# A change to a kernel

A Trainium2 kernel in raw Bass. Each change is traced through the code before it is run; then its result is given, and at the end why.

## The inputs

From the reference program:

~~~python
kernel_name = 'mk_prb_d2_jaxref_r4_50a30c'
~~~

The reference program's inputs, by name, type and shape:

~~~text
L0_attn_x: float32 [1, 4096, 256]
L0_attn_w_qkv: float32 [768, 256]
L0_attn_w_out: float32 [256, 256]
L0_attn_b_out: float32 [256]
L0_attn_proj: float32 [8, 32, 128]
L0_ffn_weight: float32 [256, 256]
L0_ffn_bias: float32 [256]
L1_attn_Wq: float32 [256, 256]
L1_attn_bq: float32 [256]
L1_attn_Wk: float32 [256, 256]
L1_attn_bk: float32 [256]
L1_attn_Wv: float32 [256, 256]
L1_attn_bv: float32 [256]
L1_attn_Wo: float32 [256, 256]
L1_attn_bo: float32 [256]
L1_attn_W1: float32 [256, 1024]
L1_attn_b1: float32 [1024]
L1_attn_W2: float32 [1024, 256]
L1_attn_b2: float32 [256]
L1_attn_g1: float32 [256]
L1_attn_beta1: float32 [256]
L1_attn_g2: float32 [256]
L1_attn_beta2: float32 [256]
L1_ffn_Wfc_s: float32 [256, 1024]
L1_ffn_bfc_s: float32 [1024]
L1_ffn_Wproj_s: float32 [1024, 256]
L1_ffn_bproj_s: float32 [256]
L1_ffn_Wr: float32 [256, 8]
L1_ffn_Wfc: float32 [8, 256, 1024]
L1_ffn_bfc: float32 [8, 1024]
L1_ffn_Wproj: float32 [8, 1024, 256]
L1_ffn_bproj: float32 [8, 256]
~~~

## The kernel

This version passes the check below. Parts that the changes do not touch are left out, as marked.

~~~python
from contextlib import ExitStack
import concourse.bass as bass
from concourse import mybir
f32 = mybir.dt.float32
bf16 = mybir.dt.bfloat16
u32 = mybir.dt.uint32
ALU = mybir.AluOpType
ACT = mybir.ActivationFunctionType
AX = mybir.AxisListType
P = 128
N_TOK = 4096
D = 256
DC = D // P
BLK = 512
NB = N_TOK // BLK
TPB = BLK // P
EPS = 1e-5
H0, HD0, F0 = 8, 32, 128
WIN = 32
# ... lines 20 to 25 left out
Q_PART = (0, 0, 1, 1, 0, 2)
# ... lines 27 to 30 left out
HID = 1024
HC = HID // P
NE = 8
NT = N_TOK // P
TOPK = 2
ET = 256
ESUB = ET // P
NTILE = (N_TOK * TOPK + NE * (ET - 1)) // ET
SLOTS = NTILE * ET
EBUF = 3
def semaphores(nc, ctx, phase, names):
    return {n: ctx.enter_context(nc.semaphore(f"{phase}_{n}")) for n in names.split()}
class Chain:
    def __init__(self, eng, sem):
        self.eng, self.sem, self.base, self.n = eng, sem, 0, 0
    def step(self, ins):
        self.n += 1
        ins.then_inc(self.sem, 1)
        self.eng.wait_ge(self.sem, self.base + self.n)
    def mark(self, ins):
        self.n += 1
        ins.then_inc(self.sem, 1)
def wait_alone(eng, sem, value, spare):
    eng.wait_ge(sem, value)
    eng.sem_inc(spare, 1)
def start_at_one(eng, *sems):
    for s in sems:
        eng.sem_inc(s, 1)
def bcast(ap, n):
    return ap.unsqueeze(len(ap.shape)).to_broadcast(list(ap.shape) + [n])
BANKS = 4
# ... lines 62 to 65 left out
def front(nc, io, scr, LG):
    with ExitStack() as ctx:
        def sb(name, shape, dt=f32):
            return ctx.enter_context(nc.sbuf_tensor("f_" + name, shape, dt))
        S = semaphores(nc, ctx, "f", "x_load x2_load tab_load wq_load pj_load wr_load w_load ident_ok consts pchain zero_ok "
                 "p_fill p_drain x_fill x_drain f_fill f_drain w_fill w_drain b_fill b_drain g_fill g_drain c_fill c_drain "
                 "wd_fill wd_drain chain0 chain1 chain2 chainf chainw rstd0_in rstd0_out rstd1_in rstd1_out rstd2_out pool1 "
                 "xn_ready xd_ready feat xb_ready den_ready xn1_ready z_ready rot_ready hi_ready r1_ready mid_ready lo_ready "
                 "wq_ready bias_ok store_t store_p store_v store_r store_x store_z spare")
        ident = sb("ident", [P, P])
        winmask = sb("winmask", [P, P])
        ones32 = sb("ones32", [P, HD0])
        mhalf = sb("mhalf", [P, TPB])
# ... lines 79 to 111 left out
        attT = sb("attT", [P, DC, BLK])
        X2 = sb("X2", [P, TPB, D])
        XN1 = sb("XN1", [P, TPB, D])
        Z = sb("Z", [P, TPB, D])
        xn1T = sb("xn1T", [P, DC, BLK])
        zT = sb("zT", [P, DC, BLK])
# ... lines 118 to 135 left out
        W = ctx.enter_context(nc.psum_tensor("f_W", [P, 2, BLK], f32))
        G = ctx.enter_context(nc.psum_tensor("f_G", [P, 2, BLK], f32))
# ... lines 138 to 146 left out
        block = ctx.enter_context(nc.Block())
        @block.sync
        def _(sp):
            def rows(t, i):
                return t[bass.ds(i * BLK, BLK), :].rearrange("(t p) c -> p t c", p=P)
# ... lines 152 to 212 left out
        def _(pool):
# ... lines 214 to 228 left out
            c.step(G_.affine_select(out=wv3, in_=wv3, compare_op=ALU.is_ge, fill=0.0,
                                    base=WIN - 1, pattern=[[WIN, P // WIN], [0, WIN]], channel_multiplier=-1))
# ... lines 231 to 260 left out
                        G_.tensor_tensor(bias0[:, 0, :], bias0[:, 0, :], bias0[:, 1, :], ALU.add).then_inc(S["bias_ok"], 1)
# ... lines 262 to 277 left out
        def _(act):
            A = nc.scalar
# ... lines 280 to 286 left out
            for it in range(ROUNDS):
# ... lines 288 to 303 left out
                if b is not None:
                    act.wait_ge(S["rstd2_out"], 2 * b + 2)
                    at_least(act, S["store_x"], b * 16)
                    for t in range(TPB):
                        A.activation(XN1[:, t, :], X2[:, t, :], ACT.Identity, bias=mr1[:, t:t + 1],
                                     scale=rstd1[:, t:t + 1]).then_inc(S["xn1_ready"], 1)
# ... lines 310 to 330 left out
                if b is not None:
# ... lines 332 to 337 left out
                    for k in range(DC):
                        act.wait_ge(S["b_fill"], b * NB_ + DC + k + 1)
                        A.activation(zT[:, k, :], G[:, k, :], ACT.Identity,
                                     bias=be1c[:, k:k + 1], scale=g1c[:, k:k + 1]).then_inc(S["b_drain"], 1)
# ... lines 342 to 346 left out
        def _(dve):
# ... lines 348 to 368 left out
                wait_alone(dve, c.sem, c.base + c.n, S["spare"])
# ... lines 370 to 427 left out
            def turn(d, m):
                dve.wait_ge(S["c_fill"], d * NC + m + 1)
                if m == 0:
                    dve.wait_ge(S["tab_load"], 16 * (d + 1))
                    at_least(dve, S["lo_ready"], d * 4)
                n, odd = m // 2, m % 2
                bank = G[:, m % 2, :]
                to = rs if odd else rc
                V.scalar_tensor_tensor(to[:, 2 * n, :], bank, bqk[:, m:m + 1], tab[:, odd, :], ALU.add, ALU.mult)
                V.scalar_tensor_tensor(to[:, 2 * n + 1, :], bank, bqk[:, m:m + 1], tab[:, 1 - odd, :],
                                       ALU.add, ALU.mult).then_inc(S["c_drain"], 1)
# ... lines 439 to 447 left out
            for it in range(ROUNDS):
# ... lines 449 to 470 left out
                if p is not None:
                    quantise(p)
                    if it == 0:
                        dve.wait_ge(S["wr_load"], 16)
                        dve.wait_ge(S["xd_ready"], 1)
                        w1 = wraw[:].rearrange("p c n -> p (c n)")
# ... lines 477 to 485 left out
        def _(pe):
            T = nc.tensor
            def transposes(bank, src, k):
                for t in range(TPB):
                    last = T.transpose(bank[:, t * P:(t + 1) * P], src[:, t, k * P:(k + 1) * P], ident[:])
                return last
# ... lines 492 to 660 left out
    def dram(name, shape, dt=f32):
# ... lines 662 to 668 left out
ROUTE_STEPS = (1, 2, 4, 8, 16)
def route(nc, io, LG, share, slot, owner):
    with ExitStack() as ctx:
        def sb(name, shape, dt=f32):
            return ctx.enter_context(nc.sbuf_tensor("r_" + name, shape, dt))
        S = semaphores(nc, ctx, "r", "tri_ok pchain both_ok counted chain num_load gate_in gate_out")
# ... lines 675 to 690 left out
        ps = ctx.enter_context(nc.psum_tensor("r_ps", [P, 2, BLK], f32))
        block = ctx.enter_context(nc.Block())
        flat = lambda t: t[:].rearrange("p t e -> p (t e)")
        @block.sync
        def _(sp):
            sp.dma_start(flat(idxkey), io["idxkey"].partition_broadcast(P)).then_inc(S["num_load"], 16)
            sp.dma_start(flat(num), io["tilenum"].partition_broadcast(P)).then_inc(S["num_load"], 16)
        @block.scalar
        def _(act):
            act.wait_ge(S["gate_in"], 1)
            nc.scalar.activation(gt[1][:], gt[0][:], ACT.Exp).then_inc(S["gate_out"], 1)
        @block.gpsimd
        def _(pool):
            nc.gpsimd.memset(tri[:], 1.0).then_inc(S["pchain"], 1)
            pool.wait_ge(S["pchain"], 1)
            nc.gpsimd.affine_select(out=tri[:], in_=tri[:], compare_op=ALU.is_gt, fill=0.0, base=0,
                                    pattern=[[1, P]], channel_multiplier=-1).then_inc(S["tri_ok"], 1)
            nc.gpsimd.memset(ones[:], 1.0).then_inc(S["tri_ok"], 1)
        @block.tensor
        def _(pe):
            pe.wait_ge(S["tri_ok"], 2)
            pe.wait_ge(S["both_ok"], 1)
            nc.tensor.matmul(ps[:, 0, 0:NT * NE], tri[:], flat(both), start=True, stop=True).then_inc(S["counted"], 1)
            nc.tensor.matmul(ps[:, 1, 0:NT * NE], ones[:], flat(both), start=True, stop=True).then_inc(S["counted"], 1)
        @block.vector
        def _(dve):
# ... lines 717 to 747 left out
            spare = run[1 - len(ROUTE_STEPS) % 2]
# ... lines 749 to 782 left out
SOFT_SCALE = float(HD1) ** -0.5
# ... lines 784 to 787 left out
def attention(nc, io, scr, slot):
    with ExitStack() as ctx:
        def sb(name, shape, dt=f32):
            return ctx.enter_context(nc.sbuf_tensor("a_" + name, shape, dt))
        def pb(name, shape, dt=f32):
            return ctx.enter_context(nc.psum_tensor("a_" + name, shape, dt))
        S = semaphores(nc, ctx, "a", "first load0 load1 ones_ok ident_ok pchain chain qk_done exp_done av_done o_copied "
                 "mp_full mp_free negmax_ready negmaxT_copied negmax_load "
                 "normed att_store row_load0 row_load1 row_store0 row_store1 spare")
        load = (S["load0"], S["load1"])
        LOADS = (NB + 1) * len(Q_PART) + 1
# ... lines 799 to 820 left out
        block = ctx.enter_context(nc.Block())
        @block.gpsimd
        def _(pool):
# ... lines 824 to 829 left out
            nc.gpsimd.affine_select(out=identf[:], in_=identf[:], compare_op=ALU.not_equal, fill=1.0,
                                    base=0, pattern=[[-1, P]], channel_multiplier=1).then_inc(S["pchain"], 1)
            pool.wait_ge(S["pchain"], 3)
            nc.gpsimd.tensor_copy(identb[:], identf[:]).then_inc(S["ident_ok"], 1)
# ... lines 834 to 848 left out
        def _(sp):
# ... lines 850 to 864 left out
            def load_group(G):
                early = S["first"] if G == 0 else load[G % 2]
# ... lines 867 to 900 left out
        def _(pe):
            T = nc.tensor
            def room(e):
                pe.wait_ge(S["mp_free"], e + 1)
# ... lines 905 to 911 left out
            def negmax_transpose(e, slot, n):
                room(e)
                wait_alone(pe, S["negmax_ready"], n + 1, S["spare"])
                T.transpose(negT_ps(slot), negparts[:].rearrange("p r c -> p (r c)"), identb[:]).then_inc(S["mp_full"], 1)
# ... lines 916 to 921 left out
            def score(n, j, b, c):
                u, h = c // HG, c % HG
                pe.wait_ge(S["exp_done"], n * CHUNKS + freed_by(c) + 1 + EXPS)
                T.matmul(ST[:, bank_of(c), :], KS[j][:, h, u * P:(u + 1) * P],
                         QS[j][:, bass.ds((b * HG + h) * BLK, BLK)], start=True, stop=True).then_inc(S["qk_done"], 1)
# ... lines 927 to 967 left out
            pe.wait_ge(S["ident_ok"], 1)
# ... lines 969 to 973 left out
            pe.wait_ge(load[0], (LOADS - FIRST) * 16)
# ... lines 975 to 977 left out
            for G in range(NG):
# ... lines 979 to 981 left out
                if not last:
                    pe.wait_ge(load[1 - j], (LOADS * ((G + 1) // 2 + 1) - (0 if G % 2 == 0 else FIRST)) * 16)
# ... lines 984 to 988 left out
        def _(act):
            act.sem_inc(S["exp_done"], EXPS)
            act.sem_inc(S["av_done"], KT)
            act.sem_inc(S["o_copied"], 1)
            def exp(n, c):
# ... lines 994 to 999 left out
                nc.scalar.activation(PT[:, c % RING, :], ST[:, bank_of(c), :], ACT.Exp,
                                     scale=SOFT_SCALE).then_inc(S["exp_done"], 1)
            def one_block(n, more):
# ... lines 1003 to 1009 left out
                nc.scalar.copy(OS[:], OT[:]).then_inc(S["o_copied"], 1)
# ... lines 1011 to 1016 left out
        def _(dve):
# ... lines 1018 to 1020 left out
            dve.sem_inc(S["mp_free"], 2)
            def maximum(e, slot, x):
                dve.wait_ge(S["mp_full"], e + 1)
                V.reduce_max(MX[:, x:x + 1], MP[:, slot, :, :].rearrange("p a n -> p (a n)"), AX.X).then_inc(S["mp_free"], 1)
# ... lines 1025 to 1030 left out
            def spread(n, e, slot, after):
# ... lines 1032 to 1034 left out
                V.tensor_copy(negT[:], negT_ps(slot)).then_inc(S["negmaxT_copied"], 1)
                dve.wait_ge(S["negmaxT_copied"], n + 1)
                dve.sem_inc(S["mp_free"], 1)
            def normalise(n, e, slot):
                dve.wait_ge(S["mp_full"], e + 1)
                o4 = MP[:, slot, 0, :].rearrange("p (t h e) -> p t h e", t=TPB, h=HG)
                c.step(V.reciprocal(rd[:], o4[:, :, :, HD1]))
                dve.wait_ge(S["att_store"], n * 16 + 1)
                V.tensor_tensor(AO[:].rearrange("p t (h e) -> p t h e", h=HG), o4[:, :, :, 0:HD1],
                                bcast(rd[:], HD1), ALU.mult).then_inc(S["normed"], 1)
                dve.wait_ge(S["normed"], n + 1 + 1)
                dve.sem_inc(S["mp_free"], 1)
            def one_block(n, more1, more2):
                c.base, c.n, k = FIRST + n * STEPS, 0, 0
# ... lines 1049 to 1058 left out
                            k += 1
                        if x == 2 * TURN_OUT:
                            normalise(n, first + k, (HEAD_EVENTS + k) % 2)
                            k += 1
                        if x == 2 * TURN_MAX and more1:
                            spread(n + 1, first + k, (HEAD_EVENTS + k) % 2, True)
                            k += 1
            for x in range(PAIRS):
                maximum(x, x % 2, x)
            shifts(0, PAIRS - 1)
            spread(0, PAIRS, PAIRS % 2, False)
            for x in range(LEAD):
                maximum(PAIRS + 1 + x, (PAIRS + 1 + x) % 2, x)
            assert c.n == FIRST
            with dve.Fori(0, NG * NB - 2) as n:
                one_block(n, True, True)
                assert c.n == STEPS
            n = NG * NB - 2
            one_block(n, True, False)
            one_block(n + 1, False, False)
# ... lines 1079 to 1267 stand in the diff
        S = semaphores(nc, ctx, "e", "load0 load1 load2 ident_ok pchain turned rows_ready up_done hid_ready "
                 "down_done y_ready store0 store1 store2 spare")
        load = (S["load0"], S["load1"], S["load2"])
        store = (S["store0"], S["store1"], S["store2"])
        ident = sb("ident", [P, P])
        WF = [sb(f"WF{j}", [P, DC, HID]) for j in range(EBUF)]
        WP = [sb(f"WP{j}", [P, HC, D]) for j in range(EBUF)]
        BF = [sb(f"BF{j}", [P, HC]) for j in range(EBUF)]
        BP = [sb(f"BP{j}", [P, D]) for j in range(EBUF)]
        XS = [sb(f"XS{j}", [P, ESUB, D]) for j in range(EBUF)]
        xT = [sb(f"xT{j}", [P, DC, ET]) for j in range(EBUF)]
        hT = [sb(f"hT{j}", [P, HC, ET]) for j in range(EBUF)]
        Y = [sb(f"Y{j}", [P, ESUB, D]) for j in range(EBUF)]
        UPB = 4
        UP = ctx.enter_context(nc.psum_tensor("e_up", [P, UPB, BLK], f32))
        DN = ctx.enter_context(nc.psum_tensor("e_dn", [P, ESUB, BLK], f32))
        TP = ctx.enter_context(nc.psum_tensor("e_tp", [P, BLK], f32))
        LOADS = 5
        ROUNDS = NTILE // EBUF
        assert ROUNDS * EBUF == NTILE
        block = ctx.enter_context(nc.Block())
        @block.gpsimd
        def _(pool):
            nc.gpsimd.memset(ident[:], 0.0).then_inc(S["pchain"], 1)
# ... lines 1292 to 1297 stand in the diff
            def fetch(j, n):
                e = sp.value_load(owner[0:1, bass.ds(n, 1)], min_val=0, max_val=NE - 1)
                one = bass.ds(e, 1)
                sp.dma_start(XS[j][:], scr["xs"][bass.ds(n * ET, ET), :].rearrange(
                    "(t p) c -> p t c", p=P)).then_inc(load[j], 16)
                sp.dma_start(WF[j][:], io["Wfc"][one, :, :].rearrange("o (c p) n -> p (o c) n", p=P)).then_inc(load[j], 16)
                sp.dma_start(BF[j][:], io["bfc"][:, one, :].rearrange("p o c -> p (o c)")).then_inc(load[j], 16)
                sp.dma_start(WP[j][:], io["Wproj"][one, :, :].rearrange("o (c p) n -> p (o c) n", p=P)).then_inc(load[j], 16)
                sp.dma_start(BP[j][:], io["bproj"][one, :].rearrange("o n -> (o n)").partition_broadcast(P)).then_inc(load[j], 16)
            def put(j, n):
                sp.dma_start(scr["ys"][bass.ds(n * ET, ET), :].rearrange("(t p) c -> p t c", p=P),
                             Y[j][:]).then_inc(store[j], 16)
            for j in range(EBUF):
                fetch(j, j)
            with sp.Fori(0, ROUNDS - 1) as g:
                for j in range(EBUF):
                    n = g * EBUF + j
                    sp.wait_ge(S["y_ready"], (n + 1) * ESUB + 1)
                    put(j, n)
                    fetch(j, n + EBUF)
            for j in range(EBUF):
                n = (ROUNDS - 1) * EBUF + j
                sp.wait_ge(S["y_ready"], (n + 1) * ESUB + 1)
                put(j, n)
            for j in range(EBUF):
                sp.wait_ge(store[j], ROUNDS * 16 + 1)
        @block.tensor
        def _(pe):
            T = nc.tensor
            def turn(j, n):
                pe.wait_ge(S["rows_ready"], n + 1)
                for t in range(ESUB):
                    for k in range(DC):
                        last = T.transpose(TP[:, k * ET + t * P:k * ET + (t + 1) * P], XS[j][:, t, k * P:(k + 1) * P], ident[:])
                last.then_inc(S["turned"], 1)
            def up(j, n, m):
                u = n * HC + m
                pe.wait_ge(S["hid_ready"], u + 1)
                for k in range(DC):
                    last = T.matmul(UP[:, m % UPB, 0:ET], WF[j][:, k, m * P:(m + 1) * P], xT[j][:, k, :],
                                    start=k == 0, stop=k == DC - 1)
                last.then_inc(S["up_done"], 1)
            def down(j, n, m):
                pe.wait_ge(S["hid_ready"], n * HC + m + 1 + UPB)
                for t in range(ESUB):
                    if m == 0:
                        pe.wait_ge(S["y_ready"], n * ESUB + 1)
                    last = T.matmul(DN[:, t, 0:D], hT[j][:, m, t * P:(t + 1) * P], WP[j][:, m, :],
                                    start=m == 0, stop=m == HC - 1)
                    if m == HC - 1:
                        last.then_inc(S["down_done"], 1)
# ... lines 1349 to 1359 left out
            pe.wait_ge(S["ident_ok"], 1)
            pe.wait_ge(load[0], LOADS * 16)
            turn(0, 0)
            pe.wait_ge(S["rows_ready"], 2)
            up(0, 0, 0)
            with pe.Fori(0, ROUNDS - 1) as g:
                for j in range(EBUF):
                    nxt = (j + 1) % EBUF
                    tile(j, g * EBUF + j, (load[nxt], (g + 1 + (j + 1) // EBUF) * LOADS * 16, nxt))
            for j in range(EBUF):
                n = (ROUNDS - 1) * EBUF + j
                tile(j, n, (load[j + 1], ROUNDS * LOADS * 16, j + 1) if j + 1 < EBUF else None)
        @block.scalar
        def _(act):
            act.sem_inc(S["hid_ready"], UPB)
            with act.Fori(0, ROUNDS) as g:
                for j in range(EBUF):
                    act.wait_ge(load[j], (g + 1) * LOADS * 16)
                    for m in range(HC):
                        act.wait_ge(S["up_done"], (g * EBUF + j) * HC + m + 1)
                        nc.scalar.activation(hT[j][:, m, :], UP[:, m % UPB, 0:ET], ACT.Gelu_apprx_tanh,
                                             bias=BF[j][:, m:m + 1]).then_inc(S["hid_ready"], 1)
        @block.vector
        def _(dve):
            V = nc.vector
            dve.sem_inc(S["rows_ready"], 1)
            def spread(j, n):
                dve.wait_ge(S["turned"], n + 1)
                V.tensor_copy(xT[j][:].rearrange("p c n -> p (c n)"), TP[:]).then_inc(S["rows_ready"], 1)
            def finish(j, n, g):
                for t in range(ESUB):
                    dve.wait_ge(S["down_done"], n * ESUB + t + 1)
                    if t == 0:
                        dve.wait_ge(store[j], g * 16 + 1)
                    V.tensor_tensor(Y[j][:, t, :], DN[:, t, 0:D], BP[j][:], ALU.add).then_inc(S["y_ready"], 1)
            spread(0, 0)
            with dve.Fori(0, ROUNDS - 1) as g:
                for j in range(EBUF):
                    spread((j + 1) % EBUF, g * EBUF + j + 1)
                    finish(j, g * EBUF + j, g)
            for j in range(EBUF):
                n = (ROUNDS - 1) * EBUF + j
# ... lines 1402 to 1489 stand in the diff
        share = ctx.enter_context(nc.sbuf_tensor("g_share", [P, TOPK, NT], f32))
        slot = ctx.enter_context(nc.sbuf_tensor("g_slot", [P, TOPK, NT], u32))
        owner = ctx.enter_context(nc.sbuf_tensor("g_owner", [P, NTILE], u32))
        with nc.sbuf_tensor("g_logits", [P, NT, NE], f32) as LG:
# ... lines 1494 to 1501 stand in the diff
    from concourse.bass_utils import run_bass_kernel_spmd
    nc = bacc.Bacc("TRN2", target_bir_lowering=False, num_devices=1)
    arrays = layouts({name: np.asarray(a) for name, a in inputs.items()})
    io = {name: nc.dram_tensor(name, a.shape, mybir.dt.from_np(a.dtype), kind="ExternalInput").ap()
          for name, a in arrays.items()}
    io["out"] = nc.dram_tensor("out", (N_TOK, D), f32, kind="ExternalOutput").ap()
    program(nc, io)
    result = run_bass_kernel_spmd(nc, [arrays], core_ids=[0])
    return result.results[0]["out"].reshape(1, N_TOK, D)
~~~

## The check

Each version is built for the chip and then run in the instruction-level simulator with its race detector on. The run must end, and the outputs must be finite and agree with the reference within bounds. A version can fail by a data race, a semaphore race, a deadlock, NaN or inf, wrong values, a read of memory that it has not written, or a refusal by the build. The simulator fills memory that was never written with NaN and refuses most reads of bytes that still belong to an earlier tile.

## Change 1, to the kernel above

~~~diff
--- before.py
+++ after.py
@@ -1079,189 +1079,7 @@
             e = HEAD_EVENTS + (n + 1) * EVENTS - LEAD + 1
             c.base, c.n = FIRST + (n + 1) * STEPS + 1, 0
             normalise(n + 2, e, e % 2)
-FF_A_USES = 12
-FF_D_USES = 4
-FF_CHAIN = 12
-def tail(nc, io, scr, slot, share):
-    with ExitStack() as ctx:
-        acc = ctx.enter_context(nc.sbuf_tensor("t_acc", [P, NB * TPB, D], f32))
-        xT = ctx.enter_context(nc.sbuf_tensor("t_xT", [P, DC, N_TOK], f32))
-        YG = ctx.enter_context(nc.sbuf_tensor("t_YG", [P, NT, TOPK, D], f32))
-        xT_load = ctx.enter_context(nc.semaphore("t_xT_load"))
-        y_load = ctx.enter_context(nc.semaphore("t_y_load"))
-        feed_forward(nc, io, scr, acc, xT, YG, slot, xT_load, y_load)
-        shared_expert(nc, io, acc, xT, YG, share, xT_load, y_load)
-def feed_forward(nc, io, scr, acc, xT, YG, slot, xT_load, y_load):
-    with ExitStack() as ctx:
-        def sb(name, shape, dt=f32):
-            return ctx.enter_context(nc.sbuf_tensor("p_" + name, shape, dt))
-        S = semaphores(nc, ctx, "p", "w_load in_load pchain chain ident_ok a_filled a_drained d_filled d_drained "
-                 "rstd_in rstd_out z_ready acc_done spare")
-        wo = sb("wo", [P, DC, D])
-        w1 = sb("w1", [P, DC, HID])
-        w2 = sb("w2", [P, HC, D])
-        b1c = sb("b1c", [P, HC])
-        g2c = sb("g2c", [P, DC])
-        be2c = sb("be2c", [P, DC])
-        bob = sb("bob", [P, D])
-        b2b = sb("b2b", [P, D])
-        ident = sb("ident", [P, P])
-        mhalf = sb("mhalf", [P, TPB])
-        ATT = sb("ATT", [P, TPB, D])
-        XN1 = sb("XN1", [P, TPB, D])
-        RES = sb("RES", [P, TPB, D])
-        Y = sb("Y", [P, TPB, D])
-        attT = sb("attT", [P, DC, BLK])
-        zT = sb("zT", [P, DC, BLK])
-        hT = sb("hT", [P, HC, BLK])
-        st = sb("st", [P, TPB, 6])
-        mv = sb("mv", [P, TPB, 2])
-        ve = sb("ve", [P, TPB])
-        rstd = sb("rstd", [P, TPB])
-        ps = ctx.enter_context(nc.psum_tensor("p_ps", [P, 2 * BANKS, BLK], f32))
-        def abank(u):
-            return ps[:, u % BANKS, :]
-        def dbank(u):
-            return ps[:, BANKS + u % BANKS, :]
-        A_ATT, A_Z, A_H = 0, DC, 2 * DC
-        D_WO, D_W2 = 0, 2
-        weights = (
-            (wo[:], io["Wo"].rearrange("(c p) n -> p c n", p=P)),
-            (w1[:], io["W1"].rearrange("(c p) n -> p c n", p=P)),
-            (w2[:], io["W2"].rearrange("(c p) n -> p c n", p=P)),
-            (b1c[:], io["b1c"]), (g2c[:], io["g2c"]), (be2c[:], io["be2c"]),
-            (bob[:], io["bo"].partition_broadcast(P)), (b2b[:], io["b2"].partition_broadcast(P)),
-        )
-        block = ctx.enter_context(nc.Block())
-        @block.sync
-        def _(sp):
-            start_at_one(sp, S["acc_done"])
-            def rows(t, i):
-                return t[bass.ds(i * BLK, BLK), :].rearrange("(t p) c -> p t c", p=P)
-            for dst, src in weights:
-                sp.dma_start(dst, src).then_inc(S["w_load"], 16)
-            with sp.Fori(0, NB) as i:
-                sp.wait_ge(S["acc_done"], i * TPB + 1)
-                sp.dma_start(ATT[:], rows(scr["att"], i)).then_inc(S["in_load"], 16)
-                sp.dma_start(XN1[:], rows(scr["xn1"], i)).then_inc(S["in_load"], 16)
-                sp.dma_start(RES[:], rows(scr["resid"], i)).then_inc(S["in_load"], 16)
-            sp.dma_start(xT[:], scr["xn1T"].rearrange("(c p) n -> p c n", p=P)).then_inc(xT_load, 16)
-        @block.gpsimd
-        def _(pool):
-            nc.gpsimd.memset(ident[:], 0.0).then_inc(S["pchain"], 1)
-            pool.wait_ge(S["pchain"], 1)
-            nc.gpsimd.affine_select(out=ident[:], in_=ident[:], compare_op=ALU.not_equal, fill=1.0,
-                                    base=0, pattern=[[-1, P]], channel_multiplier=1).then_inc(S["ident_ok"], 1)
-            nc.gpsimd.memset(mhalf[:], -0.5).then_inc(S["pchain"], 1)
-            pool.wait_ge(S["pchain"], 2)
-            with pool.Fori(0, NB) as i:
-                pool.wait_ge(S["rstd_in"], i + 1)
-                nc.gpsimd.tensor_tensor(rstd[:], ve[:], mhalf[:], ALU.pow).then_inc(S["rstd_out"], 1)
-            for t in range(NT):
-                for k in range(TOPK):
-                    nc.gpsimd.indirect_dma_start(
-                        out=YG[:, t, k, :], out_offset=None, in_=scr["ys"],
-                        in_offset=bass.IndirectOffsetOnAxis(ap=slot[:, k, t:t + 1], axis=0)).then_inc(y_load, 16)
-        @block.scalar
-        def _(act):
-            act.sem_inc(S["a_drained"], BANKS)
-            act.wait_ge(S["w_load"], 16 * len(weights))
-            with act.Fori(0, NB) as i:
-                fil = i * FF_A_USES
-                for k in range(DC):
-                    act.wait_ge(S["a_filled"], fil + A_ATT + k + 1)
-                    nc.scalar.copy(attT[:, k, :], abank(A_ATT + k)).then_inc(S["a_drained"], 1)
-                for k in range(DC):
-                    act.wait_ge(S["a_filled"], fil + A_Z + k + 1)
-                    nc.scalar.activation(zT[:, k, :], abank(A_Z + k), ACT.Identity,
-                                         bias=be2c[:, k:k + 1], scale=g2c[:, k:k + 1]).then_inc(S["a_drained"], 1)
-                for m in range(HC):
-                    act.wait_ge(S["a_filled"], fil + A_H + m + 1)
-                    nc.scalar.activation(hT[:, m, :], abank(A_H + m), ACT.Relu,
-                                         bias=b1c[:, m:m + 1]).then_inc(S["a_drained"], 1)
-        @block.vector
-        def _(dve):
-            V = nc.vector
-            c = Chain(dve, S["chain"])
-            dve.sem_inc(S["d_drained"], BANKS)
-            dve.wait_ge(S["w_load"], 16 * len(weights))
-            with dve.Fori(0, NB) as i:
-                c.base, c.n = i * FF_CHAIN, 0
-                dve.wait_ge(S["in_load"], (i + 1) * 48)
-                b2 = lambda b: b[:].unsqueeze(1).to_broadcast([P, 2, D])
-                for u in range(2):
-                    dve.wait_ge(S["d_filled"], i * FF_D_USES + D_WO + u + 1)
-                    V.tensor_tensor(Y[:, 2 * u:2 * u + 2, :], dbank(D_WO + u).rearrange("p (t n) -> p t n", t=2),
-                                    b2(bob), ALU.add).then_inc(S["d_drained"], 1)
-                    dve.wait_ge(S["d_drained"], i * FF_D_USES + BANKS + D_WO + u + 1)
-                    c.step(V.tensor_tensor(Y[:, 2 * u:2 * u + 2, :], Y[:, 2 * u:2 * u + 2, :],
-                                           XN1[:, 2 * u:2 * u + 2, :], ALU.add))
-                    c.step(V.tensor_tensor(RES[:, 2 * u:2 * u + 2, :], RES[:, 2 * u:2 * u + 2, :],
-                                           Y[:, 2 * u:2 * u + 2, :], ALU.add))
-                for t in range(TPB):
-                    c.mark(V.bn_stats(st[:, t, :], Y[:, t, :]))
-                wait_alone(dve, S["chain"], c.base + c.n, S["spare"])
-                for t in range(TPB):
-                    c.mark(V.bn_aggr(mv[:, t, :], st[:, t, :]))
-                dve.wait_ge(S["chain"], c.base + c.n)
-                V.tensor_scalar(ve[:], mv[:, :, 1], EPS, None, ALU.add).then_inc(S["rstd_in"], 1)
-                dve.wait_ge(S["rstd_out"], i + 1)
-                for t in range(TPB):
-                    V.tensor_scalar(Y[:, t, :], Y[:, t, :], mv[:, t, 0:1], rstd[:, t:t + 1],
-                                    ALU.subtract, ALU.mult).then_inc(S["z_ready"], 1)
-                for u in range(2):
-                    dve.wait_ge(S["d_filled"], i * FF_D_USES + D_W2 + u + 1)
-                    dst = acc[:, bass.ds(i * TPB + 2 * u, 2), :]
-                    V.tensor_tensor(dst, dbank(D_W2 + u).rearrange("p (t n) -> p t n", t=2),
-                                    RES[:, 2 * u:2 * u + 2, :], ALU.add).then_inc(S["d_drained"], 1)
-                    dve.wait_ge(S["d_drained"], i * FF_D_USES + BANKS + D_W2 + u + 1)
-                    V.tensor_tensor(dst, dst, b2(b2b), ALU.add).then_inc(S["acc_done"], 2)
-                assert c.n == FF_CHAIN, c.n
-        @block.tensor
-        def _(pe):
-            T = nc.tensor
-            pe.wait_ge(S["ident_ok"], 1)
-            pe.wait_ge(S["w_load"], 16 * len(weights))
-            with pe.Fori(0, NB) as i:
-                abase, dbase = i * FF_A_USES, i * FF_D_USES
-                def transposes(src, use, k):
-                    pe.wait_ge(S["a_drained"], abase + use + k + 1)
-                    for t in range(TPB):
-                        last = T.transpose(abank(use + k)[:, t * P:(t + 1) * P], src[:, t, k * P:(k + 1) * P], ident[:])
-                    last.then_inc(S["a_filled"], 1)
-                pe.wait_ge(S["in_load"], (i + 1) * 48)
-                for k in range(DC):
-                    transposes(ATT, A_ATT, k)
-                pe.wait_ge(S["a_drained"], abase + BANKS + A_ATT + DC)
-                for t in range(TPB):
-                    if t % 2 == 0:
-                        pe.wait_ge(S["d_drained"], dbase + D_WO + t // 2 + 1)
-                    for k in range(DC):
-                        last = T.matmul(dbank(D_WO + t // 2)[:, t % 2 * D:(t % 2 + 1) * D], attT[:, k, t * P:(t + 1) * P],
-                                        wo[:, k, :], start=k == 0, stop=k == DC - 1)
-                    if t % 2:
-                        last.then_inc(S["d_filled"], 1)
-                pe.wait_ge(S["z_ready"], (i + 1) * TPB)
-                for k in range(DC):
-                    transposes(Y, A_Z, k)
-                for m in range(HC):
-                    pe.wait_ge(S["a_drained"], abase + A_H + m + 1)
-                    if m == 0:
-                        pe.wait_ge(S["a_drained"], abase + BANKS + A_Z + DC)
-                    for k in range(DC):
-                        last = T.matmul(abank(A_H + m), w1[:, k, m * P:(m + 1) * P], zT[:, k, :],
-                                        start=k == 0, stop=k == DC - 1)
-                    last.then_inc(S["a_filled"], 1)
-                pe.wait_ge(S["a_drained"], abase + BANKS + A_H + HC)
-                for t in range(TPB):
-                    if t % 2 == 0:
-                        pe.wait_ge(S["d_drained"], dbase + D_W2 + t // 2 + 1)
-                    for k in range(HC):
-                        last = T.matmul(dbank(D_W2 + t // 2)[:, t % 2 * D:(t % 2 + 1) * D], hT[:, k, t * P:(t + 1) * P],
-                                        w2[:, k, :], start=k == 0, stop=k == HC - 1)
-                    if t % 2:
-                        last.then_inc(S["d_filled"], 1)
-def routed_experts(nc, io, scr, owner):
+def routed_experts(nc, io, scr, owner, tt):
     with ExitStack() as ctx:
         def sb(name, shape, dt=f32):
             return ctx.enter_context(nc.sbuf_tensor("e_" + name, shape, dt))
@@ -1292,6 +1110,10 @@
             pool.wait_ge(S["pchain"], 1)
             nc.gpsimd.affine_select(out=ident[:], in_=ident[:], compare_op=ALU.not_equal, fill=1.0,
                                     base=0, pattern=[[-1, P]], channel_multiplier=1).then_inc(S["ident_ok"], 1)
+            pool.wait_ge(S["up_done"], EBUF * HC)
+            tail_weights(pool, io, tt)
+            for i in range(2):
+                tail_rows(pool, scr, tt, i)
         @block.sync
         def _(sp):
             start_at_one(sp, S["y_ready"], *store)
@@ -1402,88 +1224,255 @@
                 if j + 1 < EBUF:
                     spread(j + 1, n + 1)
                 finish(j, n, ROUNDS - 1)
-def shared_expert(nc, io, acc, xT, YG, share, xT_load, y_load):
+TAIL_IN = 4
+TAIL_W = 12
+UPS = 2 * HC
+TURN_Z, TURN_ATT = 6, 13
+TAIL_USES = UPS + 2 * DC
+def tail_tiles(nc, ctx):
+    def sb(name, shape, dt=f32):
+        return ctx.enter_context(nc.sbuf_tensor("t_" + name, shape, dt))
+    tt = semaphores(nc, ctx, "t", "w_load early0 early1 load0 load1")
+    tt["wo"] = sb("wo", [P, DC, D])
+    tt["w1"] = sb("w1", [P, DC, HID])
+    tt["w2"] = sb("w2", [P, HC, D])
+    tt["wfs"] = sb("wfs", [P, DC, HID])
+    tt["wps"] = sb("wps", [P, HC, D])
+    tt["b1c"] = sb("b1c", [P, HC])
+    tt["bfs"] = sb("bfs", [P, HC])
+    tt["g2c"] = sb("g2c", [P, DC])
+    tt["be2c"] = sb("be2c", [P, DC])
+    tt["bob"] = sb("bob", [P, D])
+    tt["b2b"] = sb("b2b", [P, D])
+    tt["bpb"] = sb("bpb", [P, D])
+    for name in ("ATT", "XN1", "RES"):
+        tt[name] = [sb(f"{name}{j}", [P, TPB, D]) for j in range(2)]
+    tt["xT"] = [sb(f"xT{j}", [P, DC, BLK]) for j in range(2)]
+    return tt
+def tail_weights(eng, io, tt):
+    rows = lambda w: w.rearrange("(c p) n -> p c n", p=P)
+    for dst, src in ((tt["wo"], rows(io["Wo"])), (tt["wfs"], rows(io["Wfc_s"])), (tt["wps"], rows(io["Wproj_s"])),
+                     (tt["w1"], rows(io["W1"])), (tt["w2"], rows(io["W2"])),
+                     (tt["b1c"], io["b1c"]), (tt["bfs"], io["bfc_s"]), (tt["g2c"], io["g2c"]), (tt["be2c"], io["be2c"]),
+                     (tt["bob"], io["bo"].partition_broadcast(P)), (tt["b2b"], io["b2"].partition_broadcast(P)),
+                     (tt["bpb"], io["bproj_s"].partition_broadcast(P))):
+        eng.dma_start(dst[:], src).then_inc(tt["w_load"], 16)
+def rows_load(tt, i):
+    return (tt[f"early{i}"], TAIL_IN * 16) if i < 2 else (tt[f"load{i % 2}"], i // 2 * TAIL_IN * 16)
+def tail_rows(eng, scr, tt, i):
+    j, n = i % 2, slice(i * BLK, (i + 1) * BLK)
+    there = rows_load(tt, i)[0]
+    for name, src in (("ATT", "att"), ("XN1", "xn1"), ("RES", "resid")):
+        eng.dma_start(tt[name][j][:], scr[src][n, :].rearrange("(t p) c -> p t c", p=P)).then_inc(there, 16)
+    eng.dma_start(tt["xT"][j][:], scr["xn1T"][:, n].rearrange("(c p) n -> p c n", p=P)).then_inc(there, 16)
+def tail(nc, io, scr, slot, share, tt):
     with ExitStack() as ctx:
         def sb(name, shape, dt=f32):
-            return ctx.enter_context(nc.sbuf_tensor("m_" + name, shape, dt))
-        S = semaphores(nc, ctx, "m", "load up_done hid_ready down_done down_read mixed acc_done out_store")
-        WF = sb("WF", [P, DC, HID])
-        WP = sb("WP", [P, HC, D])
-        BF = sb("BF", [P, HC])
-        BP = sb("BP", [P, D])
-        hT = sb("hT", [P, HC, BLK])
-        tmp = sb("tmp", [P, 2, D])
-        UP = ctx.enter_context(nc.psum_tensor("m_up", [P, BANKS, BLK], f32))
-        DN = ctx.enter_context(nc.psum_tensor("m_dn", [P, BANKS, BLK], f32))
-        LOADS = 4
+            return ctx.enter_context(nc.sbuf_tensor("u_" + name, shape, dt))
+        S = semaphores(nc, ctx, "u", "pchain ident_ok chain bias_ok a_filled a_drained w_filled w_drained d_filled d_drained "
+                 "rstd_in rstd_out z_ready mixed y_load0 y_load1 out_store")
+        y_load = (S["y_load0"], S["y_load1"])
+        ATT, XN1, RES, xT = tt["ATT"], tt["XN1"], tt["RES"], tt["xT"]
+        up_w, down_w = (tt["wfs"], tt["w1"]), (tt["wps"], tt["w2"])
+        ident = sb("ident", [P, P])
+        mhalf = sb("mhalf", [P, TPB])
+        bout = sb("bout", [P, D])
+        YG = [sb(f"YG{j}", [P, TPB, TOPK, D]) for j in range(2)]
+        OUT = [sb(f"OUT{j}", [P, TPB, D]) for j in range(2)]
+        Y = sb("Y", [P, TPB, D])
+        Z = sb("Z", [P, TPB, D])
+        attT = sb("attT", [P, DC, BLK])
+        zT = sb("zT", [P, DC, BLK])
+        HR = 4
+        hT = sb("hT", [P, HR, BLK])
+        st = sb("st", [P, TPB, 6])
+        mv = sb("mv", [P, TPB, 2])
+        ve = sb("ve", [P, TPB])
+        rstd = sb("rstd", [P, TPB])
+        A = ctx.enter_context(nc.psum_tensor("u_a", [P, BANKS, BLK], f32))
+        W = ctx.enter_context(nc.psum_tensor("u_w", [P, 2, BLK], f32))
+        DN = ctx.enter_context(nc.psum_tensor("u_d", [P, 2, BLK], f32))
+        pairs = lambda bank: bank.rearrange("p (t n) -> p t n", t=2)
+        def use_up(i, u):
+            return DC + i * TAIL_USES + u + (DC if u >= TURN_Z else 0) + (DC if u >= TURN_ATT else 0)
+        def use_z(i, k):
+            return DC + i * TAIL_USES + TURN_Z + k
+        def use_att(i, k):
+            return k if i == 0 else DC + (i - 1) * TAIL_USES + DC + TURN_ATT + k
         block = ctx.enter_context(nc.Block())
         @block.sync
         def _(sp):
-            sp.dma_start(WF[:], io["Wfc_s"].rearrange("(c p) n -> p c n", p=P)).then_inc(S["load"], 16)
-            sp.dma_start(BF[:], io["bfc_s"]).then_inc(S["load"], 16)
-            sp.dma_start(WP[:], io["Wproj_s"].rearrange("(c p) n -> p c n", p=P)).then_inc(S["load"], 16)
-            sp.dma_start(BP[:], io["bproj_s"].partition_broadcast(P)).then_inc(S["load"], 16)
-            with sp.Fori(0, NB) as b:
-                sp.wait_ge(S["acc_done"], (b + 1) * TPB)
-                sp.dma_start(io["out"][bass.ds(b * BLK, BLK), :].rearrange("(t p) c -> p t c", p=P),
-                             acc[:, bass.ds(b * TPB, TPB), :]).then_inc(S["out_store"], 16)
+            def put(i):
+                sp.wait_ge(S["d_drained"], 2 * (i + 1))
+                sp.dma_start(io["out"][i * BLK:(i + 1) * BLK, :].rearrange("(t p) c -> p t c", p=P),
+                             OUT[i % 2][:]).then_inc(S["out_store"], 16)
+            for i in range(2, NB):
+                put(i - 2)
+                tail_rows(sp, scr, tt, i)
+            put(NB - 2)
+            put(NB - 1)
             sp.wait_ge(S["out_store"], NB * 16)
+        @block.gpsimd
+        def _(pool):
+            nc.gpsimd.memset(ident[:], 0.0).then_inc(S["pchain"], 1)
+            pool.wait_ge(S["pchain"], 1)
+            nc.gpsimd.affine_select(out=ident[:], in_=ident[:], compare_op=ALU.not_equal, fill=1.0,
+                                    base=0, pattern=[[-1, P]], channel_multiplier=1).then_inc(S["ident_ok"], 1)
+            nc.gpsimd.memset(mhalf[:], -0.5).then_inc(S["pchain"], 1)
+            pool.wait_ge(S["pchain"], 2)
+            for i in range(NB):
+                if i >= 2:
+                    pool.wait_ge(S["mixed"], (i - 1) * TPB)
+                for t in range(TPB):
+                    for k in range(TOPK):
+                        n = i * TPB + t
+                        nc.gpsimd.indirect_dma_start(
+                            out=YG[i % 2][:, t, k, :], out_offset=None, in_=scr["ys"],
+                            in_offset=bass.IndirectOffsetOnAxis(ap=slot[:, k, n:n + 1], axis=0)).then_inc(y_load[i % 2], 16)
+                pool.wait_ge(S["rstd_in"], i + 1)
+                nc.gpsimd.tensor_tensor(rstd[:], ve[:], mhalf[:], ALU.pow).then_inc(S["rstd_out"], 1)
         @block.tensor
         def _(pe):
             T = nc.tensor
-            pe.wait_ge(xT_load, 16)
-            pe.wait_ge(S["load"], 16 * LOADS)
-            with pe.Fori(0, NB) as b:
-                def up(m):
-                    if m < BANKS:
-                        pe.wait_ge(S["hid_ready"], b * HC + 1)
-                    else:
-                        pe.wait_ge(S["hid_ready"], b * HC + m - BANKS + 1 + 1)
+            def room(use):
+                if use >= BANKS:
+                    pe.wait_ge(S["a_drained"], use - BANKS + 1)
+            def turn(src, k, use):
+                room(use)
+                for t in range(TPB):
+                    last = T.transpose(A[:, use % BANKS, t * P:(t + 1) * P], src[:, t, k * P:(k + 1) * P], ident[:])
+                last.then_inc(S["a_filled"], 1)
+            def turn_att(i):
+                pe.wait_ge(*rows_load(tt, i))
+                for k in range(DC):
+                    turn(ATT[i % 2], k, use_att(i, k))
+            def turn_z(i):
+                pe.wait_ge(S["z_ready"], (i + 1) * TPB)
+                for k in range(DC):
+                    turn(Z, k, use_z(i, k))
+            def project(i):
+                pe.wait_ge(S["a_drained"], use_att(i, DC - 1) + 1)
+                for t in range(TPB):
+                    if i and t % 2 == 0:
+                        pe.wait_ge(S["w_drained"], 2 * (i - 1) + t // 2 + 1)
                     for k in range(DC):
-                        last = T.matmul(UP[:, m % BANKS, :], WF[:, k, m * P:(m + 1) * P],
-                                        xT[:, k, bass.ds(b * BLK, BLK)], start=k == 0, stop=k == DC - 1)
-                    last.then_inc(S["up_done"], 1)
-                def down(m):
-                    pe.wait_ge(S["hid_ready"], b * HC + m + 1 + 1)
-                    for t in range(TPB):
-                        if m == 0:
-                            pe.wait_ge(S["down_read"], b * TPB + 1)
-                        last = T.matmul(DN[:, t, 0:D], hT[:, m, t * P:(t + 1) * P], WP[:, m, :],
-                                        start=m == 0, stop=m == HC - 1)
-                        if m == HC - 1:
-                            last.then_inc(S["down_done"], 1)
-                up(0)
-                for m in range(1, HC):
-                    up(m)
-                    down(m - 1)
-                down(HC - 1)
+                        last = T.matmul(W[:, t // 2, t % 2 * D:(t % 2 + 1) * D], attT[:, k, t * P:(t + 1) * P],
+                                        tt["wo"][:, k, :], start=k == 0, stop=k == DC - 1)
+                    if t % 2:
+                        last.then_inc(S["w_filled"], 1)
+            def up(i, u):
+                m, half, use = u % HC, u // HC, use_up(i, u)
+                room(use)
+                if u == HC:
+                    pe.wait_ge(S["a_drained"], use_z(i, DC - 1) + 1)
+                src = zT if half else xT[i % 2]
+                for k in range(DC):
+                    last = T.matmul(A[:, use % BANKS, :], up_w[half][:, k, m * P:(m + 1) * P], src[:, k, :],
+                                    start=k == 0, stop=k == DC - 1)
+                last.then_inc(S["a_filled"], 1)
+            def down(i, u):
+                m, half = u % HC, u // HC
+                pe.wait_ge(S["a_drained"], use_up(i, u) + 1)
+                for t in range(TPB):
+                    if u == 0 and i and t % 2 == 0:
+                        pe.wait_ge(S["d_drained"], 2 * (i - 1) + t // 2 + 1)
+                    last = T.matmul(DN[:, t // 2, t % 2 * D:(t % 2 + 1) * D], hT[:, u % HR, t * P:(t + 1) * P],
+                                    down_w[half][:, m, :], start=u == 0 and t % 2 == 0, stop=u == UPS - 1 and t % 2 == 1)
+                    if u == UPS - 1 and t % 2:
+                        last.then_inc(S["d_filled"], 1)
+            pe.wait_ge(S["ident_ok"], 1)
+            turn_att(0)
+            pe.wait_ge(tt["w_load"], TAIL_W * 16)
+            for i in range(NB):
+                project(i)
+                for u in range(UPS):
+                    if u == TURN_Z:
+                        turn_z(i)
+                    if u == TURN_ATT and i + 1 < NB:
+                        turn_att(i + 1)
+                    up(i, u)
+                    if u:
+                        down(i, u - 1)
+                    elif i:
+                        down(i - 1, UPS - 1)
+            down(NB - 1, UPS - 1)
         @block.scalar
         def _(act):
-            act.sem_inc(S["hid_ready"], 1)
-            act.wait_ge(S["load"], 16 * LOADS)
-            with act.Fori(0, NB) as b:
-                for m in range(HC):
-                    act.wait_ge(S["up_done"], b * HC + m + 1)
-                    nc.scalar.activation(hT[:, m, :], UP[:, m % BANKS, :], ACT.Gelu_apprx_tanh,
-                                         bias=BF[:, m:m + 1]).then_inc(S["hid_ready"], 1)
+            def copy_att(i):
+                for k in range(DC):
+                    use = use_att(i, k)
+                    act.wait_ge(S["a_filled"], use + 1)
+                    nc.scalar.copy(attT[:, k, :], A[:, use % BANKS, :]).then_inc(S["a_drained"], 1)
+            def copy_z(i):
+                for k in range(DC):
+                    use = use_z(i, k)
+                    act.wait_ge(S["a_filled"], use + 1)
+                    nc.scalar.activation(zT[:, k, :], A[:, use % BANKS, :], ACT.Identity, bias=tt["be2c"][:, k:k + 1],
+                                         scale=tt["g2c"][:, k:k + 1]).then_inc(S["a_drained"], 1)
+            copy_att(0)
+            act.wait_ge(tt["w_load"], TAIL_W * 16)
+            for i in range(NB):
+                for u in range(UPS):
+                    if u == TURN_Z:
+                        copy_z(i)
+                    if u == TURN_ATT and i + 1 < NB:
+                        copy_att(i + 1)
+                    m, use = u % HC, use_up(i, u)
+                    act.wait_ge(S["a_filled"], use + 1)
+                    nc.scalar.activation(hT[:, u % HR, :], A[:, use % BANKS, :], ACT.Relu if u >= HC else ACT.Gelu_apprx_tanh,
+                                         bias=(tt["b1c"] if u >= HC else tt["bfs"])[:, m:m + 1]).then_inc(S["a_drained"], 1)
         @block.vector
         def _(dve):
             V = nc.vector
-            dve.sem_inc(S["down_read"], 1)
-            dve.wait_ge(S["load"], 16 * LOADS)
-            dve.wait_ge(y_load, NT * TOPK * 16)
-            with dve.Fori(0, NB) as b:
+            c = Chain(dve, S["chain"])
+            over = lambda b, n: b[:].unsqueeze(1).to_broadcast([P, n, D])
+            def drain(i):
+                j = i % 2
+                if i >= 2:
+                    dve.wait_ge(S["out_store"], (i - 1) * 16)
+                for u in range(2):
+                    dve.wait_ge(S["d_filled"], 2 * i + u + 1)
+                    V.tensor_tensor(OUT[j][:, 2 * u:2 * u + 2, :], pairs(DN[:, u, :]), RES[j][:, 2 * u:2 * u + 2, :],
+                                    ALU.add).then_inc(S["d_drained"], 1)
+            dve.wait_ge(tt["w_load"], TAIL_W * 16)
+            c.step(V.tensor_tensor(bout[:], tt["b2b"][:], tt["bpb"][:], ALU.add))
+            for i in range(NB):
+                j = i % 2
+                dve.wait_ge(*rows_load(tt, i))
+                c.step(V.tensor_tensor(XN1[j][:], XN1[j][:], over(tt["bob"], TPB), ALU.add))
+                for u in range(2):
+                    dve.wait_ge(S["w_filled"], 2 * i + u + 1)
+                    V.tensor_tensor(Y[:, 2 * u:2 * u + 2, :], pairs(W[:, u, :]), XN1[j][:, 2 * u:2 * u + 2, :],
+                                    ALU.add).then_inc(S["w_drained"], 1)
+                if i:
+                    drain(i - 1)
+                dve.wait_ge(S["w_drained"], 2 * (i + 1))
                 for t in range(TPB):
-                    n = b * TPB + t
-                    a = acc[:, bass.ds(n, 1), :].rearrange("p o c -> p (o c)")
-                    for k in range(TOPK):
-                        y = YG[:, bass.ds(n, 1), k, :].rearrange("p o c -> p (o c)")
-                        V.scalar_tensor_tensor(a, y, share[:, k, bass.ds(n, 1)], a, ALU.mult, ALU.add).then_inc(S["mixed"], 1)
-                        dve.wait_ge(S["mixed"], n * TOPK + k + 1)
-                    dve.wait_ge(S["down_done"], n + 1)
-                    V.tensor_tensor(tmp[:, t % 2, :], DN[:, t, 0:D], BP[:], ALU.add).then_inc(S["down_read"], 1)
-                    dve.wait_ge(S["down_read"], n + 1 + 1)
-                    V.tensor_tensor(a, tmp[:, t % 2, :], a, ALU.add).then_inc(S["acc_done"], 1)
+                    c.mark(V.bn_stats(st[:, t, :], Y[:, t, :]))
+                dve.wait_ge(S["chain"], c.n)
+                for t in range(TPB):
+                    c.mark(V.bn_aggr(mv[:, t, :], st[:, t, :]))
+                dve.wait_ge(S["chain"], c.n)
+                V.tensor_scalar(ve[:], mv[:, :, 1], EPS, None, ALU.add).then_inc(S["rstd_in"], 1)
+                dve.wait_ge(S["rstd_out"], i + 1)
+                for t in range(TPB):
+                    V.tensor_scalar(Z[:, t, :], Y[:, t, :], mv[:, t, 0:1], rstd[:, t:t + 1],
+                                    ALU.subtract, ALU.mult).then_inc(S["z_ready"], 1)
+                c.step(V.tensor_tensor(RES[j][:], RES[j][:], Y[:], ALU.add))
+                c.step(V.tensor_tensor(RES[j][:], RES[j][:], over(bout, TPB), ALU.add))
+                dve.wait_ge(y_load[j], (i // 2 + 1) * TPB * TOPK * 16)
+                for k in range(TOPK):
+                    for t in range(TPB):
+                        ins = V.scalar_tensor_tensor(RES[j][:, t, :], YG[j][:, t, k, :], share[:, k, i * TPB + t:i * TPB + t + 1],
+                                                     RES[j][:, t, :], ALU.mult, ALU.add)
+                        if k == 0:
+                            c.mark(ins)
+                        else:
+                            ins.then_inc(S["mixed"], 1)
+                    if k == 0:
+                        dve.wait_ge(S["chain"], c.n)
+                dve.wait_ge(S["mixed"], (i + 1) * TPB)
+            drain(NB - 1)
 def program(nc, io):
     scr = scratch(nc)
     with ExitStack() as ctx:
@@ -1494,8 +1483,10 @@
             front(nc, io, scr, LG)
             route(nc, io, LG, share, slot, owner)
         attention(nc, io, scr, slot)
-        routed_experts(nc, io, scr, owner)
-        tail(nc, io, scr, slot, share)
+        with ExitStack() as late:
+            tt = tail_tiles(nc, late)
+            routed_experts(nc, io, scr, owner, tt)
+            tail(nc, io, scr, slot, share, tt)
 def kernel(**inputs):
     import numpy as np
     import concourse.bacc as bacc
~~~

### Trace

1. The diff, hunk by hunk.
 - `feed_forward` and the old `tail` go, with `acc`, the full `xT`, the full `YG`, `xT_load` and `y_load`. `routed_experts` gains `tt`.
 - The experts' pool stream gains a wait on `up_done`, then `tail_weights` and `tail_rows` for i = 0, 1.
 - `shared_expert` goes. New are `tail_tiles` (weights, double ATT/XN1/RES/xT, semaphores `w_load early0 early1 load0 load1`) and a fully unrolled `tail` with PSUM `A` (4 banks), `W` (2) and `DN` (2).
 - `tail` numbers the uses of `A` through `use_up`, `use_z` and `use_att`, with `a_filled` and `a_drained`.
 - `program` opens `tt` around the experts and the tail.

2. Space. The `tt` tiles take 2048 + 4·8192 + 80 + 3072 + 24576 + 8192 = 70736 bytes per partition. The experts take 512 + 3·24576 + 96 + 3072 + 3·6144 = 95840. With share, slot and owner the total is near 167 KB, against about 208 KiB. PSUM is 7 banks in the experts and 8 in the tail. Both fit.

3. Early loads. `pool.wait_ge(S["up_done"], EBUF * HC)` waits for 24, and the experts reach 39·8 = 312, so it is met. `tail_weights` lists twelve pairs and `TAIL_W = 12`, so 192 is the exact total. `tail_rows` issues four DMAs, giving 64 on `early0` and 64 on `early1`. The targets are `t_` tiles, which outlive the experts' tiles. The scratch rows come from phases before the experts; their closing store waits are in lines left out.

4. Accumulation in `DN`. For u = 0, t = 0 has start set and clears the bank's bits. t = 1 has no start and its columns 256..511 have clear bits, so it overwrites. Later u values add. The Trainium skill's PSUM page gives this idiom (first flag only on the first matmul in a bank and quadrant, disjoint columns). In `W` each group finishes before the next start. Values are sound.

5. Buffer reuse by the loads. `tail_rows(sp, scr, tt, i)` follows `put(i - 2)`, which waits for `d_drained` ≥ 2(i−1). By then the PE has issued `d_filled` for block i−2, after its last read of ATT and xT, and the DVE has read XN1 and RES. `load0` reaches 64 for i = 2; the loads of i = 4 need `drain(2)`, after both readers passed that wait. Ordered.

6. `hT` ring of 4. ACT writes slot u%4 after `up(i, u)` fills. On the PE `down(u−4)` stands before `up(u−2)`, and matmuls complete in program order, so the old slot is read by then. `attT` and `zT` are likewise rewritten only after later transposes on the same PE queue. No overlap.

7. Is the wait on `out_store` exact? `drain(2)` waits `out_store` ≥ 16 before rewriting OUT[0]. `put(0)` needs `d_drained` ≥ 2 and `put(1)` needs ≥ 4, both available before `drain(2)`, and SP waits for no store between them. If both were in flight together on the one semaphore, partial increments of both could reach 16. The skill's DMA page warns of just this for two DMAs sharing a semaphore. This is a possible fault, unless a wait that DVE has passed already covers both stores.

8. Numbering of `A`, first trip. Attention turns take uses 0, 1. For i = 0: u0..5 take 2..7, z takes 8, 9, u6..12 take 10..16. `use_att(1, k)` = 2 + 0 + 2 + 13 + k = 17, 18. u13..15 take 19..21. Block 1 begins at 2 + 20 = 22. Fills are issued in the same order, so use n is fill n+1.

9. Middle trip, i = 3: base 62. u0..5 take 62..67, z 68, 69, u6..12 take 70..76, attention of block 4 takes 2 + 60 + 15 = 77, 78, and u13..15 take 79..81. Contiguous with base 82.

10. Last trip, i = 7: base 142. u0..5 take 142..147, z 148, 149, u6..12 take 150..156; after `up(7, 12)` `a_filled` is 157. The turn is guarded by `if u == TURN_ATT and i + 1 < NB`, false for i = 7, so no attention fills are made. Does `use_up` drop them too? It adds `(DC if u >= TURN_ATT else 0)` with no test of i. So `use_up(7, 13)` = 142 + 13 + 2 + 2 = 159, although this is fill 158.

11. Follow both engines. PE `up(7, 13)`: `room(159)` needs `a_drained` ≥ 156; it passes, and `a_filled` becomes 158. `down(7, 12)` needs `a_drained` ≥ 157, which ACT gives after u = 12. `up(7, 14)`: `room(160)` needs 157, passes, and `a_filled` becomes 159. `down(7, 13)` needs `a_drained` ≥ 160.

12. ACT at u = 13 runs `act.wait_ge(S["a_filled"], use + 1)`, which is 160. `a_filled` is 159 and only `up(7, 15)` could raise it. That stands after `down(7, 13)` on the PE. `a_drained` remains 157. ACT waits for PE and PE for ACT. No other line increments either semaphore, and no `sem_inc` gives credit. The stop holds on every schedule.

13. The remaining DVE and pool waits. Pool's gathers for i wait `mixed` ≥ (i−1)·4, from DVE trip i−2. `y_load[j]` waits for every increment then issued on it: 128 for i = 0, 512 for i = 6. RES passes through `c.step` and the chain wait before k = 1. `drain(i-1)` in trip i needs `d_filled` from `down(i-1, 15)`, after `project(i)` on the PE, so no earlier cycle forms. At the end DVE waits in `drain(7)` and SP in `put(6)` or `put(7)` according to progress; `put(7)` never gets its data.

14. Weighing. Step 7 is a doubt that needs two stores overlapping. Steps 10 to 12 are a certain stop in the last block, caused by two use numbers reserved for a turn that is not issued. The certain fault ranks first: the forecast is that the run does not end, with ACT waiting for `a_filled` 160 and PE for `a_drained` 160.

Verdict before the run: it deadlocks (chance of passing: 3 in 100).

### Result

The version deadlocked.

~~~text
DeadlockException: Deadlock detected!
simulate(): machine quiescent with 45 timeline(s) still parked — deadlock:
  core 0 I-17929: parked on SemWait { wait: SyncWait { sync_type: semaphore, id: 219, ant_name: Some("u_d_drained"), wait_mode: sem_ge_imm, wait_value: Some(16), wait_reg: None }, receive_overhead_ns: 0 }
  core 0 I-19445: parked on SemWait { wait: SyncWait { sync_type: semaphore, id: 215, ant_name: Some("u_a_drained"), wait_mode: sem_ge_imm, wait_value: Some(160), wait_reg: None }, receive_overhead_ns: 29 }
  core 0 I-19780: parked on SemWait { wait: SyncWait { sync_type: semaphore, id: 214, ant_name: Some("u_a_filled"), wait_mode: sem_ge_imm, wait_value: Some(160), wait_reg: None }, receive_overhead_ns: 8 }
[cut]
~~~

## Trying a fix

Steps 10 to 12 found it: parked `u_a_filled` and `u_a_drained` at 160, with SP on `u_d_drained` 16 behind them. `use_up` must reserve attention uses only when issued. Step 7's shared `out_store` is split too: one semaphore per OUT slot orders its increments.

~~~diff
--- before.py
+++ after.py
@@ -1271,6 +1271,7 @@
             return ctx.enter_context(nc.sbuf_tensor("u_" + name, shape, dt))
         S = semaphores(nc, ctx, "u", "pchain ident_ok chain bias_ok a_filled a_drained w_filled w_drained d_filled d_drained "
-                 "rstd_in rstd_out z_ready mixed y_load0 y_load1 out_store")
+                 "rstd_in rstd_out z_ready mixed y_load0 y_load1 out_store0 out_store1")
         y_load = (S["y_load0"], S["y_load1"])
+        out_store = (S["out_store0"], S["out_store1"])
         ATT, XN1, RES, xT = tt["ATT"], tt["XN1"], tt["RES"], tt["xT"]
         up_w, down_w = (tt["wfs"], tt["w1"]), (tt["wps"], tt["w2"])
@@ -1295,5 +1296,5 @@
         pairs = lambda bank: bank.rearrange("p (t n) -> p t n", t=2)
         def use_up(i, u):
-            return DC + i * TAIL_USES + u + (DC if u >= TURN_Z else 0) + (DC if u >= TURN_ATT else 0)
+            return DC + i * TAIL_USES + u + (DC if u >= TURN_Z else 0) + (DC if u >= TURN_ATT and i + 1 < NB else 0)
         def use_z(i, k):
             return DC + i * TAIL_USES + TURN_Z + k
@@ -1306,5 +1307,5 @@
                 sp.wait_ge(S["d_drained"], 2 * (i + 1))
                 sp.dma_start(io["out"][i * BLK:(i + 1) * BLK, :].rearrange("(t p) c -> p t c", p=P),
-                             OUT[i % 2][:]).then_inc(S["out_store"], 16)
+                             OUT[i % 2][:]).then_inc(out_store[i % 2], 16)
             for i in range(2, NB):
                 put(i - 2)
@@ -1312,5 +1313,6 @@
             put(NB - 2)
             put(NB - 1)
-            sp.wait_ge(S["out_store"], NB * 16)
+            for j in range(2):
+                sp.wait_ge(out_store[j], NB // 2 * 16)
         @block.gpsimd
         def _(pool):
@@ -1430,5 +1432,5 @@
                 j = i % 2
                 if i >= 2:
-                    dve.wait_ge(S["out_store"], (i - 1) * 16)
+                    dve.wait_ge(out_store[j], i // 2 * 16)
                 for u in range(2):
                     dve.wait_ge(S["d_filled"], 2 * i + u + 1)
~~~

`use_up(7, 13)` becomes 157, so uses 157 to 159 match fills 158 to 160, and `down(7, 15)` finds `a_drained` 160. Each OUT slot's four stores bring its semaphore to 64; the next store on a slot is issued only after `drain` has passed its wait. One more semaphore is needed, which should fit. The hidden risk is a race or wrong values that the deadlock masked; the ring orders traced above make that less likely than a pass. Chance of passing: 86 in 100.

The patched version passed the check.

The run confirms that the deadlock is gone and the outputs agree; the patched version was not run on a chip. The numbering hunk cures the stop. The `out_store` split was not tested alone, so that part is not proven by the run. Nothing of the change is given up beyond one more semaphore. A wait in `put` for the previous store would also order the increments.

## Why change 1 failed

The rule comes from the code: a wait for `use + 1` passes only if that many increments are issued that do not themselves stand behind the wait. Before the change `feed_forward` stepped by `FF_A_USES` and issued all twelve uses in every trip, so no number was reserved for a turn left out. The cycle is in the program's own waits, so a chip would hang too (not run).

The trace in hindsight. Steps 10 to 12 decided it. Step 13 has a slip: "SP in `put(6)` or `put(7)`". Only `put(7)` is possible: `down(6, 15)` follows `up(7, 0)`, so `drain(6)` completes and `d_drained` reaches 14.

No run showed the doubt of step 7 as a failure of its own. By the code it does not hold: before `drain(2)` DVE has passed `load1` ≥ 64, whose loads (`tail_rows` for i = 3) stand behind `put(0)` and `put(1)` on SP's queue over the same 16 engines, and by the DMA page each engine's increment lands only after its earlier writes, so both stores are complete by then. The Trainium skill's DMA page asks for one semaphore per in-flight slot, which the patched version has. Step 3 left the closing store waits to unprinted lines.

To carry over. When a pipeline computes semaphore targets from a closed-form use number, evaluate it in each block where a guard leaves work out (here the last), and compare each reserved turn with the guard under which both engines issue it.
